# Value bias moved into the cross-attention output step, split load of the attention output, and batched router vector operations

A Trainium2 kernel in raw Bass, reviewed for correctness before it was run.

## The reference

~~~python
import numpy as np
import jax
import jax.numpy as jnp
def _softmax(x, axis=-1):
    return jax.nn.softmax(x, axis=axis)
def _gelu(x):
    return jax.nn.gelu(x, approximate=True)
def _silu(x):
    return jax.nn.silu(x)
def _sigmoid(x):
    return jax.nn.sigmoid(x)
def _layernorm(x, axis=-1, eps=1e-05):
    m = jnp.mean(x, axis=axis, keepdims=True)
    v = jnp.var(x, axis=axis, keepdims=True)
    return (x - m) / jnp.sqrt(v + eps)
def _scatter_add(tgt, idx, src, axis=0):
    return tgt.at[idx].add(src)
def _segment_sum(src, seg, n):
    return jax.ops.segment_sum(src, seg, n)
kernel_name = 'mk_perceiver_d1_seqx_r2_7343de'
def setup_inputs(seed: int=0):
    np.random.seed(seed)
    _w = jnp.asarray
    def _rec_inputs():
        import jax
        import jax.numpy as jnp
        _rk = jax.random.key(seed)
        x = -0.0002928 + 1 * jax.random.normal(jax.random.fold_in(_rk, 1), (16, 64, 512), jnp.float32)
        _lenS = 64 - jax.random.randint(jax.random.fold_in(_rk, 7), (16,), 0, max(1, 64 // 4) + 1, jnp.int32)
        _lenS2 = 1601 - jax.random.randint(jax.random.fold_in(_rk, 8), (16,), 0, max(1, 1601 // 4) + 1, jnp.int32)
        _ctx_1024P = jax.random.normal(jax.random.fold_in(_rk, 11), (16, 16, 512), jnp.float32)
        _ctx_1024c = jax.random.dirichlet(jax.random.fold_in(_rk, 511), 0.3 * jnp.ones((16,), jnp.float32), (16, 1601))
        _ctx_1024t = jnp.einsum('bsk,bkd->bsd', _ctx_1024c, _ctx_1024P)
        _ctx_1024t = _ctx_1024t * jax.lax.rsqrt(jnp.mean(jnp.square(_ctx_1024t)) + 1e-12) * 0.953939
        ctx_1024 = -1.39393e-06 + 0.999914 * (_ctx_1024t + 0.3 * jax.random.normal(jax.random.fold_in(_rk, 611), (16, 1601, 512), jnp.float32))
        return (x, ctx_1024)
    x, ctx_1024 = _rec_inputs()
    def _L0_xattn_setup():
        import jax, jax.numpy as jnp
        import numpy as np
        MODEL_DIM = 512
        NUM_HEADS = 16
        HEAD_DIM = MODEL_DIM // NUM_HEADS
        SCALE = HEAD_DIM ** (-0.5)
        key = jax.random.key(seed)
        ks = jax.random.split(key, 8)
        B, LQ, LC = (2, 1024, 1024)
        std = MODEL_DIM ** (-0.5)
        return {'query': jax.random.normal(ks[0], (B, LQ, MODEL_DIM), jnp.float32), 'context': jax.random.normal(ks[1], (B, LC, MODEL_DIM), jnp.float32), 'Wq': jax.random.normal(ks[2], (MODEL_DIM, MODEL_DIM), jnp.float32) * std, 'bq': jnp.zeros((MODEL_DIM,), jnp.float32), 'Wkv': jax.random.normal(ks[3], (MODEL_DIM, 2 * MODEL_DIM), jnp.float32) * std, 'bkv': jnp.zeros((2 * MODEL_DIM,), jnp.float32), 'Wout': jax.random.normal(ks[4], (MODEL_DIM, MODEL_DIM), jnp.float32) * std, 'bout': jnp.zeros((MODEL_DIM,), jnp.float32)}
    _L0_xattn_all = _L0_xattn_setup()
    _L0_xattn_in = {k: v for k, v in _L0_xattn_all.items() if k in ('Wq', 'bq', 'Wkv', 'bkv', 'Wout', 'bout')}
    del _L0_xattn_all
    def _L0_attn_setup():
        import jax, jax.numpy as jnp
        import numpy as np
        B, N, D = (2, 4096, 512)
        H = 16
        HD = D // H
        EPS = 1e-06
        def _feature_map(a):
            return jax.nn.elu(a) + 1.0
        key = jax.random.key(seed)
        ks = jax.random.split(key, 5)
        scale = 1.0 / np.sqrt(D)
        return {'x': jax.random.normal(ks[0], (B, N, D), dtype=jnp.float32), 'Wq': jax.random.normal(ks[1], (D, D), dtype=jnp.float32) * scale, 'Wk': jax.random.normal(ks[2], (D, D), dtype=jnp.float32) * scale, 'Wv': jax.random.normal(ks[3], (D, D), dtype=jnp.float32) * scale, 'Wo': jax.random.normal(ks[4], (D, D), dtype=jnp.float32) * scale}
    _L0_attn_all = _L0_attn_setup()
    _L0_attn_in = {k: v for k, v in _L0_attn_all.items() if k in ('Wq', 'Wk', 'Wv', 'Wo')}
    del _L0_attn_all
    def _L0_ffn_setup():
        import jax, jax.numpy as jnp
        import numpy as np
        HIDDEN = 512
        INTER = 1024
        NUM_EXPERTS = 8
        TOPK = 2
        STD = 0.02
        key = jax.random.key(seed)
        k1, k2, k3, k4 = jax.random.split(key, 4)
        return {'hidden_states': jax.random.normal(k1, (1, 1024, HIDDEN), dtype=jnp.float32), 'w1': jax.random.normal(k2, (NUM_EXPERTS, 2 * INTER, HIDDEN), dtype=jnp.float32) * STD, 'w2': jax.random.normal(k3, (NUM_EXPERTS, HIDDEN, INTER), dtype=jnp.float32) * STD, 'router_w': jax.random.normal(k4, (NUM_EXPERTS, HIDDEN), dtype=jnp.float32) * STD}
    _L0_ffn_all = _L0_ffn_setup()
    _L0_ffn_in = {k: v for k, v in _L0_ffn_all.items() if k in ('w1', 'w2', 'router_w')}
    del _L0_ffn_all
    return {'x': x, 'ctx_1024': ctx_1024, 'L0_xattn_Wq': _L0_xattn_in['Wq'], 'L0_xattn_bq': _L0_xattn_in['bq'], 'L0_xattn_Wkv': _L0_xattn_in['Wkv'], 'L0_xattn_bkv': _L0_xattn_in['bkv'], 'L0_xattn_Wout': _L0_xattn_in['Wout'], 'L0_xattn_bout': _L0_xattn_in['bout'], 'L0_attn_Wq': _L0_attn_in['Wq'], 'L0_attn_Wk': _L0_attn_in['Wk'], 'L0_attn_Wv': _L0_attn_in['Wv'], 'L0_attn_Wo': _L0_attn_in['Wo'], 'L0_ffn_w1': _L0_ffn_in['w1'], 'L0_ffn_w2': _L0_ffn_in['w2'], 'L0_ffn_router_w': _L0_ffn_in['router_w']}
def reference(x, ctx_1024, L0_xattn_Wq, L0_xattn_bq, L0_xattn_Wkv, L0_xattn_bkv, L0_xattn_Wout, L0_xattn_bout, L0_attn_Wq, L0_attn_Wk, L0_attn_Wv, L0_attn_Wo, L0_ffn_w1, L0_ffn_w2, L0_ffn_router_w):
    import jax
    import jax.numpy as jnp
    def _L0_xattn_ref(query, context, Wq, bq, Wkv, bkv, Wout, bout):
        import jax, jax.numpy as jnp
        import numpy as np
        MODEL_DIM = 512
        NUM_HEADS = 16
        HEAD_DIM = MODEL_DIM // NUM_HEADS
        SCALE = HEAD_DIM ** (-0.5)
        B, LQ, _ = query.shape
        LC = context.shape[1]
        H, D = (NUM_HEADS, HEAD_DIM)
        q = query @ Wq + bq
        kv = context @ Wkv + bkv
        kv = kv.reshape(B, LC, H, D, 2)
        k = jnp.transpose(kv[..., 0], (0, 2, 1, 3))
        v = jnp.transpose(kv[..., 1], (0, 2, 1, 3))
        q = jnp.transpose(q.reshape(B, LQ, H, D), (0, 2, 1, 3))
        scores = jnp.einsum('bhid,bhjd->bhij', q, k) * SCALE
        attn = jax.nn.softmax(scores, axis=-1)
        out = jnp.einsum('bhij,bhjd->bhid', attn, v)
        out = jnp.transpose(out, (0, 2, 1, 3)).reshape(B, LQ, H * D)
        return out @ Wout + bout
    def _L0_attn_ref(x, Wq, Wk, Wv, Wo):
        import jax, jax.numpy as jnp
        import numpy as np
        B, N, D = (2, 4096, 512)
        H = 16
        HD = D // H
        EPS = 1e-06
        def _feature_map(a):
            return jax.nn.elu(a) + 1.0
        b, n, d = x.shape
        q = _feature_map((x @ Wq.T).reshape(b, n, H, HD))
        k = _feature_map((x @ Wk.T).reshape(b, n, H, HD))
        v = (x @ Wv.T).reshape(b, n, H, HD)
        kv = jnp.einsum('bnhd,bnhm->bhdm', k, v)
        k_sum = k.sum(axis=1)
        numerator = jnp.einsum('bnhd,bhdm->bnhm', q, kv)
        denominator = jnp.einsum('bnhd,bhd->bnh', q, k_sum)[..., None]
        out = numerator / (denominator + EPS)
        out = out.reshape(b, n, d)
        return out @ Wo.T
    def _L0_ffn_ref(hidden_states, w1, w2, router_w):
        import jax, jax.numpy as jnp
        import numpy as np
        HIDDEN = 512
        INTER = 1024
        NUM_EXPERTS = 8
        TOPK = 2
        STD = 0.02
        orig_shape = hidden_states.shape
        dtype = hidden_states.dtype
        x = hidden_states.reshape(-1, orig_shape[-1])
        E = w1.shape[0]
        gating = x @ router_w.T
        probs = jax.nn.softmax(gating.astype(jnp.float32), axis=-1)
        topk_w, sel = jax.lax.top_k(probs, TOPK)
        topk_w = topk_w.astype(dtype)
        combine = (jax.nn.one_hot(sel, E, dtype=dtype) * topk_w[..., None]).sum(axis=1)
        h = jnp.einsum('td,eid->tei', x, w1)
        gate = jax.nn.silu(h[..., :INTER])
        y = h[..., INTER:] * gate
        out = jnp.einsum('tei,ehi,te->th', y, w2, combine)
        return out.reshape(orig_shape)
    x = x + _L0_xattn_ref(_layernorm(x, axis=-1), ctx_1024, L0_xattn_Wq, L0_xattn_bq, L0_xattn_Wkv, L0_xattn_bkv, L0_xattn_Wout, L0_xattn_bout)
    x = x + _L0_attn_ref(_layernorm(x, axis=-1), L0_attn_Wq, L0_attn_Wk, L0_attn_Wv, L0_attn_Wo)
    x = x + _L0_ffn_ref(_layernorm(x, axis=-1), L0_ffn_w1, L0_ffn_w2, L0_ffn_router_w)
    return x
_drawn_inputs = setup_inputs
def setup_inputs(seed=0):
    import zlib
    import numpy as np
    out = dict(_drawn_inputs(seed))
    spreads = {'L0_xattn_bq': (0.0, 0.377), 'L0_xattn_bkv': (0.0, 0.1), 'L0_xattn_bout': (0.0, 0.1)}
    factors = {'L0_attn_Wq': 7.692,
     'L0_attn_Wk': 4.494,
     'L0_ffn_w1': 3.458,
     'L0_ffn_w2': 3.347,
     'L0_ffn_router_w': 3.783}
    for name, (base, spread) in spreads.items():
        noise = np.random.default_rng([zlib.crc32(name.encode()), seed]).standard_normal(out[name].shape)
        drawn = base * np.exp(spread * noise) if base else spread * noise
        out[name] = jnp.asarray(drawn.astype(out[name].dtype))
    for name, factor in factors.items():
        out[name] = (out[name] * factor).astype(out[name].dtype)
    return out
~~~

## The kernel before

This version passed the check below.

Parts that the change does not touch are left out, as marked.

~~~python
from contextlib import ExitStack
import concourse.bass as bass
from concourse import mybir
F32 = mybir.dt.float32
F32R = mybir.dt.float32r
U32 = mybir.dt.uint32
I32 = mybir.dt.int32
ALU = mybir.AluOpType
ACT = mybir.ActivationFunctionType
AX = mybir.AxisListType
P = 128
B, LQ, D = 16, 64, 512
LC = 1601
H, HD = 16, 32
SCALE = HD ** -0.5
LN_EPS = 1e-5
LIN_EPS = 1e-6
NT = B * LQ
TT = NT // P
DT = D // P
PAIRS = H // 2
JT = -(-LC // P)
LC2 = LC + 1
CW = 256
CHUNKS = 6
CHUNK_W = [CW] * (CHUNKS - 1) + [LC2 - CW * (CHUNKS - 1)]
CHUNK_MAX = CHUNK_W[-1]
TAIL = LC - (JT - 1) * P
E, INTER = 8, 1024
IT = INTER // P
BANK = 512
BLOCK = 256
SLOTS = (2 * NT + E * (BLOCK - 1)) // BLOCK
RB = BLOCK // P
SLOTS_MIN = 2 * NT // BLOCK
PAIRS_MAX, PAIRS_MIN = (SLOTS - 2) // 2, (SLOTS_MIN - 2) // 2
SCRATCH = 4096
WC = 2
BEHIND = ["VKK", "VV", "VKK", "VV", "VKK", "VV", "VKV", "VVK"]
GAPS = 4
# ... lines 41 to 51 left out
UNITS, AT = plan_units()
NU = len(UNITS)
LAST_OF_CHUNK = [max(n for n, u in enumerate(UNITS) if u[1] == c) for c in range(CHUNKS)]
K_WHOLE = [UNITS.index(("K", CHUNKS - 1, p // 2)) for p in range(PAIRS)]
# ... lines 56 to 59 left out
def build(nc, x, ctx, wq, bq, wk, wv, bk, bv, wout, bout, lwq, lwk, lwv, lwo, router, w1, w2, out):
    q_parts = nc.dram_tensor("q_parts", (2, D, NT), F32, kind="Internal").ap()
    attn_t = nc.dram_tensor("attn_t", (D, NT), F32, kind="Internal").ap()
    rows_in = nc.dram_tensor("rows_in", (SLOTS * BLOCK, D), F32, kind="Internal").ap()
    rows_out = nc.dram_tensor("rows_out", (SLOTS * BLOCK, D), F32, kind="Internal").ap()
    with ExitStack() as whole:
        ident = whole.enter_context(nc.sbuf_tensor("ident", [P, P], F32))
        cross_attention(nc, ident, x, ctx, wq, bq, wk, wv, bk, q_parts, attn_t, rows_in, rows_out)
        x2 = whole.enter_context(nc.sbuf_tensor("x2", [P, TT, D], F32))
        weight = whole.enter_context(nc.sbuf_tensor("weight", [P, TT, 8], F32))
        place = whole.enter_context(nc.sbuf_tensor("place", [P, 2, TT], U32))
        slot_expert = whole.enter_context(nc.sbuf_tensor("slot_expert", [1, SLOTS + 1], I32))
        slot_pairs = whole.enter_context(nc.sbuf_tensor("slot_pairs", [1, 1], I32))
        linear_attention(nc, ident, x, attn_t, bv, wout, bout, lwq, lwk, lwv, lwo, router,
                         x2, weight, place, slot_expert, slot_pairs, rows_in)
        experts(nc, ident, x2, weight, place, slot_expert, slot_pairs, rows_in, rows_out, w1, w2, out)
def cross_attention(nc, ident, x, ctx, wq, bq, wk, wv, bk, q_parts, attn_t, rows_in, rows_out):
    with ExitStack() as mem:
        def sb(name, shape, dt=F32):
            return mem.enter_context(nc.sbuf_tensor(name, shape, dt))
        wk_hi = sb("wk_hi", [P, DT, D], F32R)
        wk_lo = sb("wk_lo", [P, DT, D], F32R)
        wv_hi = sb("wv_hi", [P, DT, D], F32R)
        wv_lo = sb("wv_lo", [P, DT, D], F32R)
        bk_sb = sb("bk_sb", [P, DT])
        queries(nc, ident, x, wq, bq, wk, wv, bk, wk_hi, wk_lo, wv_hi, wv_lo, bk_sb, q_parts)
        attend(nc, ident, ctx, wk_hi, wk_lo, wv_hi, wv_lo, bk_sb, q_parts, attn_t, rows_in, rows_out)
def queries(nc, ident, x, wq, bq, wk, wv, bk, wk_hi, wk_lo, wv_hi, wv_lo, bk_sb, q_parts):
    with ExitStack() as mem:
        def sb(name, shape, dt=F32):
            return mem.enter_context(nc.sbuf_tensor(name, shape, dt))
        def sem(name):
            return mem.enter_context(nc.semaphore(name))
        xs = sb("xs", [P, TT, D])
        xn = sb("xn", [P, TT, D])
        xn_t = sb("xn_t", [P, DT, NT])
        wq_sb = sb("wq_sb", [P, DT, D])
        wk_raw = sb("wk_raw", [P, DT, D])
# ... lines 98 to 102 left out
        rstd = sb("rstd", [P, TT])
        q_t = sb("q_t", [P, DT, NT])
        q_hi = sb("q_hi", [P, DT, NT], F32R)
        q_lo = sb("q_lo", [P, DT, NT], F32R)
        ps_t = [mem.enter_context(nc.psum_tensor(f"ps_t{i}", [P, DT, P], F32)) for i in range(2)]
        ps_q = [mem.enter_context(nc.psum_tensor(f"ps_q{i}", [P, BANK], F32)) for i in range(2)]
        x_loaded = [sem(f"x_loaded{i}") for i in range(4)]
        wq_loaded, bias_loaded = sem("wq_loaded"), sem("bias_loaded")
        wk_loaded, wv_loaded = sem("wk_loaded"), sem("wv_loaded")
        ident_zero, ident_made = sem("ident_zero"), sem("ident_made")
# ... lines 113 to 118 left out
        def _(sp):
            xv = x.rearrange("(t p) d -> p t d", p=P)
            for i in range(4):
                sp.dma_start(xs[:, 2 * i:2 * i + 2, :], xv[:, 2 * i:2 * i + 2, :]).then_inc(x_loaded[i], 16)
            sp.dma_start(wq_sb[:], wq.rearrange("(t p) n -> p t n", p=P)).then_inc(wq_loaded, 16)
            sp.dma_start(bq_sb[:], bq).then_inc(bias_loaded, 16)
            sp.dma_start(bk_sb[:], bk).then_inc(bias_loaded, 16)
            sp.dma_start(wk_raw[:], wk.rearrange("(t p) n -> p t n", p=P)).then_inc(wk_loaded, 16)
            sp.dma_start(wv_raw[:], wv.rearrange("(t p) n -> p t n", p=P)).then_inc(wv_loaded, 16)
            sp.wait_ge(q_hi_done, 1)
            sp.dma_start(q_parts[0].rearrange("(g p) n -> p g n", p=P), q_hi[:].bitcast(F32)).then_inc(q_stored, 16)
            sp.wait_ge(q_lo_done, 1)
            sp.dma_start(q_parts[1].rearrange("(g p) n -> p g n", p=P), q_lo[:].bitcast(F32)).then_inc(q_stored, 16)
            sp.wait_ge(q_stored, 32)
        @block.gpsimd
        def _(pool):
            nc.gpsimd.memset(ident[:], 0.0).then_inc(ident_zero, 1)
            pool.wait_ge(ident_zero, 1)
            nc.gpsimd.affine_select(out=ident[:], in_=ident[:], compare_op=ALU.not_equal, fill=1.0, base=0,
                                    pattern=[[-1, P]], channel_multiplier=1).then_inc(ident_made, 1)
            pool.wait_ge(wk_loaded, 16)
            pool.wait_ge(w_hi_done, 1)
            nc.gpsimd.tensor_tensor(wk_lo[:], wk_raw[:], wk_hi[:].bitcast(F32), ALU.subtract).then_inc(w_lo_done, 1)
            pool.wait_ge(wv_loaded, 16)
            pool.wait_ge(w_hi_done, 2)
            nc.gpsimd.tensor_tensor(wv_lo[:], wv_raw[:], wv_hi[:].bitcast(F32), ALU.subtract).then_inc(w_lo_done, 1)
        @block.vector
        def _(dve):
            for t in range(TT):
                dve.wait_ge(x_loaded[t // 2], 16)
                nc.vector.bn_stats(stats[:, t, :], xs[:, t, :]).then_inc(stats_done, 1)
                dve.wait_ge(stats_done, t + 1)
                nc.vector.bn_aggr(mean_var[:, t, :], stats[:, t, :]).then_inc(var_done, 1)
            dve.wait_ge(var_done, TT)
            nc.vector.tensor_scalar(std[:], mean_var[:, :, 1], LN_EPS, None, ALU.add).then_inc(var_done, 1)
            dve.wait_ge(std_done, 1)
            nc.vector.reciprocal(rstd[:], std[:]).then_inc(rstd_done, 1)
            dve.wait_ge(rstd_done, 1)
            for t in range(TT):
                nc.vector.tensor_scalar(xn[:, t, :], xs[:, t, :], mean_var[:, t, 0:1], rstd[:, t:t + 1],
                                        ALU.subtract, ALU.mult).then_inc(xn_done, 1)
            dve.wait_ge(wk_loaded, 16)
            nc.vector.tensor_copy(wk_hi[:], wk_raw[:]).then_inc(w_hi_done, 1)
            dve.wait_ge(wv_loaded, 16)
            nc.vector.tensor_copy(wv_hi[:], wv_raw[:]).then_inc(w_hi_done, 1)
            dve.wait_ge(q_copied, 2 * DT)
            nc.vector.tensor_copy(q_hi[:], q_t[:]).then_inc(q_hi_done, 1)
# ... lines 166 to 168 left out
        def _(act):
            act.wait_ge(var_done, TT + 1)
            nc.scalar.activation(std[:], std[:], ACT.Sqrt).then_inc(std_done, 1)
            for t in range(TT):
                act.wait_ge(transposed, t + 1)
                nc.scalar.copy(xn_t[:, :, t * P:(t + 1) * P], ps_t[t % 2][:]).then_inc(xnt_done, 1)
            act.wait_ge(bias_loaded, 32)
            for n in range(2 * DT):
                g, half = n // 2, n % 2
                act.wait_ge(q_done, n + 1)
                nc.scalar.activation(q_t[:, g, half * BANK:(half + 1) * BANK], ps_q[n % 2][:], ACT.Identity,
                                     bias=bq_sb[:, g:g + 1]).then_inc(q_copied, 1)
        @block.tensor
        def _(pe):
            pe.wait_ge(ident_made, 1)
            for t in range(TT):
# ... lines 185 to 187 left out
                for k in range(DT):
                    last = nc.tensor.transpose(ps_t[t % 2][:, k, :], xn[:, t, k * P:(k + 1) * P], ident[:])
                last.then_inc(transposed, 1)
            pe.wait_ge(xnt_done, TT)
# ... lines 192 to 194 left out
                if n >= 2:
                    pe.wait_ge(q_copied, n - 1)
                for k in range(DT):
                    last = nc.tensor.matmul(ps_q[n % 2][:], wq_sb[:, k, g * P:(g + 1) * P],
                                            xn_t[:, k, half * BANK:(half + 1) * BANK], start=(k == 0), stop=(k == DT - 1))
                last.then_inc(q_done, 1)
def attend(nc, ident, ctx, wk_hi, wk_lo, wv_hi, wv_lo, bk_sb, q_parts, attn_t, rows_in, rows_out):
    with ExitStack() as mem:
        def sb(name, shape, dt=F32):
            return mem.enter_context(nc.sbuf_tensor(name, shape, dt))
        def sem(name):
            return mem.enter_context(nc.semaphore(name))
        ctx_raw = [sb(f"ctx_raw{i}", [P, DT * CHUNK_MAX]) for i in range(2)]
# ... lines 208 to 211 left out
        k_parts = sb("k_parts", [P, LC2], F32R)
        v_parts = sb("v_parts", [P, JT, 2, 2 * HD], F32R)
        q_blocks = [sb(f"q_blocks{i}", [P, PAIRS // 2, 2, P], F32R) for i in range(2)]
        probs = [sb(f"probs{i}", [P, LC]) for i in range(2)]
# ... lines 216 to 219 left out
        row_inv = sb("row_inv", [P, 2])
        o_sum = sb("o_sum", [2 * HD, 2, P])
        o_t = sb("o_t", [P, DT, LQ])
        zeros = sb("zeros", [P, RB * P // 2])
        ps_s = mem.enter_context(nc.psum_tensor("ps_s", [P, 4 * BANK], F32))
        ps_kv = [mem.enter_context(nc.psum_tensor(f"ps_kv{i}", [P, BANK], F32)) for i in range(2)]
        ps_pt = mem.enter_context(nc.psum_tensor("ps_pt", [P, 4, P], F32))
        ps_o = mem.enter_context(nc.psum_tensor("ps_o", [P, 4, P], F32))
# ... lines 228 to 242 left out
        SC = [(c * BANK, min(BANK, LC2 - c * BANK)) for c in range(4)]
        TG = [list(range(g * 4, min(g * 4 + 4, JT))) for g in range(4)]
        NG = len(TG)
# ... lines 246 to 268 left out
        def _(sp):
# ... lines 270 to 286 left out
            def batch(b, par, kv):
                if not kv:
                    tail = rows_out[(2 * PAIRS_MIN + 3) * BLOCK:, :].rearrange("(p r) d -> p (r d)", p=P)
                    w = zeros.shape[1]
                    sp.dma_start(tail.rearrange("p (r c) -> p r c", c=w),
                                 zeros[:].unsqueeze(1).to_broadcast([P, tail.shape[1] // w, w])).then_inc(tail_zeroed, 16)
                for p in range(PAIRS):
                    if p == 1 and positive(b):
                        sp.wait_ge(o_done, PAIRS * b)
                        sp.dma_start(attn_t.rearrange("(g p) n -> p g n", p=P)[:, :, bass.ds((b - 1) * LQ, LQ)],
                                     o_t[:]).then_inc(o_stored, 16)
                    if kv:
                        for k in range(pieces * p // PAIRS, pieces * (p + 1) // PAIRS):
# ... lines 300 to 314 left out
            sp.wait_ge(o_done, PAIRS * B)
            sp.dma_start(attn_t.rearrange("(g p) n -> p g n", p=P)[:, :, (B - 1) * LQ:], o_t[:]).then_inc(o_stored, 16)
            sp.wait_ge(o_stored, 16 * B)
            sp.wait_ge(rows_zeroed, 16 * pieces * (B - 1))
# ... lines 319 to 367 left out
        def _(dve):
# ... lines 369 to 385 left out
            def outputs(n, p):
                s, g = p % 2, p // 2
                dve.wait_ge(pv_done, n + 1)
                for part in range(2):
                    nc.vector.tensor_reduce(o_sum[:, part, :], ps_o[64 * part:64 * part + 64, 0:2].rearrange("p h c -> p c h"),
                                            AX.X, ALU.add).then_inc(o_halves, 1)
                dve.wait_ge(o_halves, (n + 1) * 2)
                for e in range(2):
                    ins = nc.vector.tensor_tensor(o_t[64 * s + HD * e:64 * s + HD * e + HD, g, :],
                                                  o_sum[HD * e:HD * e + HD, 0, LQ * e:LQ * e + LQ],
                                                  o_sum[HD * e:HD * e + HD, 1, LQ * e:LQ * e + LQ], ALU.add)
                ins.then_inc(o_done, 1)
            def guard(n, p):
                q = p % 2
                dve.wait_ge(scores_done, n + 1)
                nc.vector.tensor_reduce(row_max[:, q:q + 1], ps_s[:, 0:LC], AX.X, ALU.max).then_inc(max_done, 1)
                dve.wait_ge(max_done, n + 1)
                nc.vector.tensor_scalar(neg_max[:, q:q + 1], row_max[:, q:q + 1], -SCALE, None, ALU.mult
                                        ).then_inc(neg_done, 1)
            def normalise(n, p):
# ... lines 406 to 408 left out
                dve.wait_ge(inv_done, n + 1)
                nc.vector.tensor_scalar(probs[q][:], probs[q][:], row_inv[:, q:q + 1], None, ALU.mult
                                        ).then_inc(probs_done, 1)
            def rest(n, g):
# ... lines 413 to 448 left out
        def _(act):
            def copy_unit(b, par, n):
# ... lines 451 to 456 left out
                if kind == "K":
                    w = CHUNK_W[c]
                    nc.scalar.activation(k_t[par][:, which, CW * c:CW * c + w], ps_kv[bank][:, 0:w], ACT.Identity,
                                         bias=bk_sb[:, which:which + 1]).then_inc(kv_copied, 1)
                else:
                    m = rows(which)
# ... lines 463 to 500 left out
        def _(pe):
# ... lines 502 to 550 left out
            def turn(n, q, g):
# ... lines 552 to 556 left out
                elif positive(n * NG + g):
                    pe.wait_ge(pt_lo_done, n * NG + [0, None, 1, 3][g])
                for i, j in enumerate(TG[g]):
                    m = rows(j)
# ... lines 561 to 578 left out
                    values(n)
                    beside(3)
            for u in range(NU):
                unit(0, 0, u)
            scores(0, 0)
            over_batches(pe, batch)
def linear_attention(nc, ident, x, attn_t, bv, wout, bout, lwq, lwk, lwv, lwo, router,
                     x2, weight, place, slot_expert, slot_pairs, rows_in):
    with ExitStack() as mem:
        def sb(name, shape, dt=F32):
            return mem.enter_context(nc.sbuf_tensor(name, shape, dt))
        def sem(name):
            return mem.enter_context(nc.semaphore(name))
        xs = sb("xs2", [P, TT, D])
        o_t = sb("o_t2", [P, DT, NT])
        xn = sb("xn2", [P, TT, D])
        xn_t = sb("xn_t2", [P, DT, NT])
        w_sb = {n: sb(f"{n}_sb", [P, DT, D]) for n in ("wout", "lwq", "lwk", "lwv", "lwo")}
        router_sb = sb("router_sb", [P, DT, E])
        bv_sb = sb("bv_sb", [P, DT])
        bout_sb = sb("bout_sb", [P, D])
        stats = sb("stats2", [P, TT, 6])
        mean_var = sb("mean_var2", [P, TT, 2])
        std = sb("std2", [P, TT])
        rstd = sb("rstd2", [P, TT])
        q_t = sb("lq_t", [P, DT, NT])
        k_f = sb("lk", [P, TT, D])
        low = [sb(f"low{i}", [P, BANK]) for i in range(2)]
# ... lines 607 to 614 left out
        att_t = [sb(f"att_t{i}", [P, DT, P]) for i in range(2)]
        logits = sb("logits", [P, TT, E])
        prob = sb("prob", [P, TT, E])
        top = weight
        top_at = sb("top_at", [P, TT, 8], U32)
# ... lines 620 to 637 left out
        ps = [mem.enter_context(nc.psum_tensor(f"ps_l{i}", [P, BANK], F32)) for i in range(4)]
        ps_kv = mem.enter_context(nc.psum_tensor("ps_lkv", [P, 2, BANK], F32))
        ps_heads = mem.enter_context(nc.psum_tensor("ps_lheads", [P, 2, BANK], F32))
        def norm_rows(eng, t, source_ready, source, sems):
            stats_done, aggr_done, var_done, std_done, rstd_done, xn_done = sems
            if t < TT:
# ... lines 644 to 647 left out
                eng.wait_ge(aggr_done, t + 1)
                nc.vector.tensor_scalar(std[:, t:t + 1], mean_var[:, t, 1:2], LN_EPS, None, ALU.add).then_inc(var_done, 1)
            if t >= 1:
                r = t - 1
                eng.wait_ge(std_done, r + 1)
                nc.vector.reciprocal(rstd[:, r:r + 1], std[:, r:r + 1]).then_inc(rstd_done, 1)
                eng.wait_ge(rstd_done, r + 1)
                nc.vector.tensor_scalar(xn[:, r, :], source[:, r, :], mean_var[:, r, 0:1], rstd[:, r:r + 1],
                                        ALU.subtract, ALU.mult).then_inc(xn_done, 1)
        with ExitStack() as stage:
            def sem(name):
                return stage.enter_context(nc.semaphore("c1_" + name))
            o_loaded, x_loaded, bias_loaded = sem("o_loaded"), sem("x_loaded"), sem("bias_loaded")
            w_loaded = {n: sem(f"{n}_loaded") for n in w_sb}
            router_loaded = sem("router_loaded")
            o_biased, x_biased, proj_done, x_added = sem("o_biased"), sem("x_biased"), sem("proj_done"), sem("x_added")
            norm_sems = [sem(n) for n in ("stats", "aggr", "var", "std", "rstd", "xn")]
            turned, xnt_done = sem("turned"), sem("xnt_done")
            block = stage.enter_context(nc.Block())
            @block.sync
            def _(sp):
                sp.dma_start(o_t[:], attn_t.rearrange("(g p) n -> p g n", p=P)).then_inc(o_loaded, 16)
                sp.dma_start(bv_sb[:], bv).then_inc(bias_loaded, 16)
                sp.dma_start(bout_sb[:], bout).then_inc(bias_loaded, 16)
                sp.dma_start(w_sb["wout"][:], wout.rearrange("(t p) n -> p t n", p=P)).then_inc(w_loaded["wout"], 16)
                sp.dma_start(xs[:], x.rearrange("(t p) d -> p t d", p=P)).then_inc(x_loaded, 16)
                for name, w in (("lwq", lwq), ("lwk", lwk), ("lwv", lwv), ("lwo", lwo)):
                    sp.dma_start(w_sb[name][:], w.rearrange("(t p) n -> p t n", p=P)).then_inc(w_loaded[name], 16)
                sp.dma_start(router_sb[:], router.rearrange("p (t e) -> p t e", t=DT)).then_inc(router_loaded, 16)
                for name in ("lwq", "lwk", "lwv", "lwo"):
                    sp.wait_ge(w_loaded[name], 16)
                sp.wait_ge(router_loaded, 16)
            @block.scalar
            def _(act):
                act.wait_ge(o_loaded, 16)
                act.wait_ge(bias_loaded, 32)
                for g in range(DT):
                    nc.scalar.activation(o_t[:, g, :], o_t[:, g, :], ACT.Identity, bias=bv_sb[:, g:g + 1]
                                         ).then_inc(o_biased, 1)
                for t in range(TT + 1):
                    if t < TT:
                        act.wait_ge(norm_sems[2], t + 1)
                        nc.scalar.activation(std[:, t:t + 1], std[:, t:t + 1], ACT.Sqrt).then_inc(norm_sems[3], 1)
                    if t >= 1:
                        act.wait_ge(turned, t)
                        nc.scalar.copy(xn_t[:, :, (t - 1) * P:t * P],
                                       ps[2 + (t - 1) % 2][:].rearrange("p (k c) -> p k c", k=DT)).then_inc(xnt_done, 1)
            @block.vector
            def _(dve):
                dve.wait_ge(x_loaded, 16)
                dve.wait_ge(bias_loaded, 32)
                for t in range(TT):
                    nc.vector.tensor_tensor(xs[:, t, :], xs[:, t, :], bout_sb[:], ALU.add).then_inc(x_biased, 1)
                def ready(t):
                    dve.wait_ge(proj_done, t + 1)
                    dve.wait_ge(x_biased, t + 1)
                    nc.vector.tensor_tensor(x2[:, t, :], ps[t % 2][:], xs[:, t, :], ALU.add).then_inc(x_added, 1)
                    dve.wait_ge(x_added, t + 1)
                for t in range(TT + 1):
                    norm_rows(dve, t, ready, x2, norm_sems)
            @block.tensor
            def _(pe):
                pe.wait_ge(o_biased, DT)
                pe.wait_ge(w_loaded["wout"], 16)
                for t in range(TT + 2):
                    if t < TT:
                        if t >= 2:
                            pe.wait_ge(x_added, t - 1)
                        for g in range(DT):
                            last = nc.tensor.matmul(ps[t % 2][:], o_t[:, g, t * P:(t + 1) * P], w_sb["wout"][:, g, :],
                                                    start=(g == 0), stop=(g == DT - 1))
                        last.then_inc(proj_done, 1)
                    if t >= 2:
                        r = t - 2
# ... lines 722 to 724 left out
                        for k in range(DT):
                            last = nc.tensor.transpose(ps[2 + r % 2][:, k * P:(k + 1) * P], xn[:, r, k * P:(k + 1) * P],
                                                       ident[:])
                        last.then_inc(turned, 1)
        with ExitStack() as stage:
            def sem(name):
                return stage.enter_context(nc.semaphore("c2_" + name))
# ... lines 732 to 740 left out
            NF = 2 * TT
# ... lines 742 to 745 left out
            KV, HEADS, ATT_T, PROJ, TURN = 1, 2, 3, 4, 6
# ... lines 747 to 751 left out
            def _(pe):
# ... lines 753 to 764 left out
                for t in range(TT + TURN):
# ... lines 766 to 813 left out
                    if 0 <= r < TT:
                        pe.wait_ge(att_copied, r + 1)
                        if r >= 1:
                            pe.wait_ge(x_added, r)
                        for g in range(DT):
                            last = nc.tensor.matmul(ps_proj[:], att_t[r % 2][:, g, :], w_sb["lwo"][:, g, :],
                                                    start=(g == 0), stop=(g == DT - 1))
                        last.then_inc(proj_done, 1)
                    r = t - TURN
                    if 0 <= r < TT:
# ... lines 824 to 832 left out
            def _(dve):
# ... lines 834 to 844 left out
                for n in range(NF + 1):
                    if n < NF:
                        dve.wait_ge(made, n + 1)
                        if n >= 2:
                            dve.wait_ge(expo_done, n - 1)
                        nc.vector.tensor_scalar(low[n % 2][:], ps_map[n % 4], 0.0, None, ALU.min).then_inc(low_done, 1)
                    if n >= 1:
                        r = n - 1
                        dve.wait_ge(expo_done, r + 1)
                        nc.vector.scalar_tensor_tensor(out=mapped_to(r), in0=ps_map[r % 4], scalar=0.0,
                                                       in1=expo[r % 2][:], op0=ALU.max, op1=ALU.add).then_inc(mapped, 1)
                def ready(t):
                    dve.wait_ge(proj_done, t + 1)
                    nc.vector.tensor_tensor(x2[:, t, :], ps_proj[:], x2[:, t, :], ALU.add).then_inc(x_added, 1)
                    dve.wait_ge(x_added, t + 1)
                dve.wait_ge(consts_done, 1)
                for t in range(TT + TURN):
                    r = t - KV
                    if 0 <= r < TT:
# ... lines 864 to 870 left out
                        nc.vector.tensor_tensor(
                            kv_blocks[r % 2][:, :, :, P:].rearrange("p g b c -> p (g b) c"),
                            head_of[:].unsqueeze(1).to_broadcast([P, 2 * DT, DT]),
                            ps_ks[:, 0:2 * DT].unsqueeze(2).to_broadcast([P, 2 * DT, DT]), ALU.mult).then_inc(blocks_done, 1)
                    r = t - HEADS
                    if 0 <= r < TT:
# ... lines 877 to 894 left out
            def _(act):
# ... lines 896 to 901 left out
                for t in range(TT + TURN):
# ... lines 903 to 911 left out
                    if 0 <= r < TT:
                        act.wait_ge(att_turned, r + 1)
                        if r >= 2:
                            act.wait_ge(proj_done, r - 1)
                        nc.scalar.copy(att_t[r % 2][:], ps_turn[:].rearrange("p (k c) -> p k c", k=DT)
                                       ).then_inc(att_copied, 1)
# ... lines 918 to 930 left out
        with ExitStack() as stage:
            def sem(name):
                return stage.enter_context(nc.semaphore("c3_" + name))
# ... lines 934 to 952 left out
            def _(dve):
                dve.wait_ge(gated, 1)
                nc.vector.tensor_reduce(small[:, 0, :], ps[2][:, 0:TT * E].rearrange("p (t e) -> p t e", t=TT), AX.X,
                                        ALU.max).then_inc(gmax_done, 1)
                dve.wait_ge(gmax_done, 1)
                nc.vector.tensor_scalar(small[:, 1, :], small[:, 0, :], -1.0, None, ALU.mult).then_inc(gneg_done, 1)
                dve.wait_ge(gexp_done, TT)
                nc.vector.reciprocal(small[:, 3, :], small[:, 2, :]).then_inc(ginv_done, 1)
                dve.wait_ge(ginv_done, 1)
                for t in range(TT):
                    nc.vector.tensor_scalar(prob[:, t, :], logits[:, t, :], small[:, 3, t:t + 1], None, ALU.mult
                                            ).then_inc(prob_done, 1)
                for t in range(TT):
                    dve.wait_ge(prob_done, t + 1)
                    nc.vector.max(top[:, t, :], prob[:, t, :]).then_inc(top_done, 1)
                    dve.wait_ge(top_done, t + 1)
                    nc.vector.max_index(top_at[:, t, :], top[:, t, :], prob[:, t, :]).then_inc(at_done, 1)
                dve.wait_ge(at_done, TT)
                nc.vector.tensor_copy(top_f[:], top_at[:]).then_inc(atf_done, 1)
                dve.wait_ge(atf_done, 1)
                for t in range(TT):
                    for k in range(2):
                        nc.vector.tensor_scalar(picked[:, k, t, :], lane[:], top_f[:, t, k:k + 1], None,
                                                ALU.is_equal).then_inc(picked_done, 1)
                dve.wait_ge(picked_done, 2 * TT)
                nc.vector.tensor_tensor(chosen[:], picked[:, 0], picked[:, 1], ALU.add).then_inc(chosen_done, 1)
                steps = [0]
                def then(ins):
                    steps[0] += 1
                    ins.then_inc(step, 1)
                    dve.wait_ge(step, steps[0])
                then(nc.vector.memset(count[:, 0, :], 0.0))
                then(nc.vector.memset(end[:, 0:1], 0.0))
                dve.wait_ge(ranked, 1)
                for t in range(TT):
                    then(nc.vector.tensor_tensor(count[:, t + 1, :], ps[1][:, t * E:(t + 1) * E], count[:, t, :], ALU.add))
                then(nc.vector.tensor_scalar(blocks[:], count[:, TT, :], 0.0, None, ALU.is_gt))
                for j in range(1, NT // BLOCK):
                    then(nc.vector.scalar_tensor_tensor(out=blocks[:], in0=count[:, TT, :], scalar=float(BLOCK * j),
                                                        in1=blocks[:], op0=ALU.is_gt, op1=ALU.add))
                for e in range(E):
                    then(nc.vector.tensor_tensor(end[:, e + 1:e + 2], end[:, e:e + 1], blocks[:, e:e + 1], ALU.add))
                then(nc.vector.tensor_scalar(first[:], end[:, 0:E], float(BLOCK), None, ALU.mult))
                then(nc.vector.tensor_tensor(rank[:], ps[0][:, 0:TT * E].rearrange("p (t e) -> p t e", t=TT),
                                             count[:, 0:TT, :], ALU.add))
                then(nc.vector.tensor_tensor(rank[:], rank[:], first[:].unsqueeze(1).to_broadcast([P, TT, E]), ALU.add))
                for k in range(2):
                    then(nc.vector.tensor_tensor(at[:, k], rank[:], picked[:, k], ALU.mult))
# ... lines 1001 to 1012 left out
            def _(pool):
# ... lines 1014 to 1020 left out
                for t in range(TT):
                    for k in range(2):
                        nc.gpsimd.indirect_dma_start(
                            out=rows_in, out_offset=bass.IndirectOffsetOnAxis(ap=place[:, k, t:t + 1], axis=0),
                            in_=xn[:, t, :], in_offset=None).then_inc(dispatched, 16)
                pool.wait_ge(dispatched, 16 * 2 * TT)
            @block.scalar
            def _(act):
                act.wait_ge(gneg_done, 1)
                for t in range(TT):
                    nc.scalar.activation(logits[:, t, :], ps[2][:, t * E:(t + 1) * E], ACT.Exp, bias=small[:, 1, t:t + 1],
                                         accum_out=small[:, 2, t:t + 1]).then_inc(gexp_done, 1)
def experts(nc, ident, x2, weight, place, slot_expert, slot_pairs, rows_in, rows_out, w1, w2, out):
    with ExitStack() as mem:
        def sb(name, shape, dt=F32):
            return mem.enter_context(nc.sbuf_tensor(name, shape, dt))
        def sem(name):
            return mem.enter_context(nc.semaphore("e_" + name))
        RAW = 4
        TAKEN = 4
# ... lines 1041 to 1055 left out
        ps_up = [mem.enter_context(nc.psum_tensor(f"ps_up{i}", [P, 2, BLOCK], F32)) for i in range(4)]
        ps_r = [mem.enter_context(nc.psum_tensor(f"ps_r{i}", [P, DT, P], F32)) for i in range(2)]
        ps_d = [mem.enter_context(nc.psum_tensor(f"ps_d{i}", [P, D], F32)) for i in range(2)]
# ... lines 1059 to 1069 left out
        AHEAD = 2
# ... lines 1071 to 1110 left out
        def _(pool):
# ... lines 1112 to 1118 left out
            for r in range(RB):
                pool.wait_ge(down_stored[r], 16 * (end + 1))
            nc.gpsimd.tensor_tensor(stored_mark[:], ident[:, 0:1], ident[:, 1:2], ALU.subtract).then_inc(all_stored, 1)
            pool.wait_ge(all_stored, 1)
            for t in range(TT):
# ... lines 1124 to 1131 left out
        def _(act):
# ... lines 1133 to 1152 left out
            def store_down(s, r):
# ... lines 1154 to 1157 left out
                act.wait_ge(down_free, RB * s + r + 1 + RB)
                act.dma_start(rows_out[bass.ds(s * BLOCK + r * P, P), :], down[:, r, :]).then_inc(down_stored[r], 16)
            def slot(s, par, turn, last):
                first = isinstance(s, int) and s == 0
# ... lines 1162 to 1192 left out
        def _(dve):
# ... lines 1194 to 1227 left out
            for t in range(TT):
                for k in range(2):
# ... lines 1230 to 1233 left out
                    nc.vector.scalar_tensor_tensor(out=x2[:, t, :], in0=taken[n % TAKEN][:], scalar=weight[:, t, k:k + 1],
                                                   in1=x2[:, t, :], op0=ALU.mult, op1=ALU.add).then_inc(weighed, 1)
        @block.tensor
        def _(pe):
# ... lines 1238 to 1245 left out
            def up(s, par, u):
# ... lines 1247 to 1258 left out
                last.then_inc(up_done, 1)
            def down_part(s, par, part):
                r, k0 = part * RB // IT, part * RB % IT
                if part == 0:
# ... lines 1263 to 1285 left out
_OUT = "out_dram"
def kernel(x, ctx_1024, L0_xattn_Wq, L0_xattn_bq, L0_xattn_Wkv, L0_xattn_bkv, L0_xattn_Wout, L0_xattn_bout,
# ... lines 1288 to 1290 left out
    from concourse.bass_utils import run_bass_kernel_spmd
    def by_partition(v):
        return np.asarray(v).reshape(DT, P).T
    ctx = np.zeros((B + 1, DT, P, LC2), np.float32)
    ctx[:B, :, :, :LC] = np.asarray(ctx_1024).transpose(0, 2, 1).reshape(B, DT, P, LC)
    ctx = np.concatenate([ctx[:, :, :, c * CW:c * CW + CHUNK_W[c]].transpose(0, 2, 1, 3).reshape(B + 1, P, -1)
                          for c in range(CHUNKS)], axis=2)
    wkv = np.asarray(L0_xattn_Wkv).reshape(D, D, 2)
    bkv = np.asarray(L0_xattn_bkv).reshape(D, 2)
    w1 = np.asarray(L0_ffn_w1).reshape(E, 2, IT, P, DT, P).transpose(0, 2, 5, 4, 1, 3).reshape(E, IT, P, DT * 2 * P)
    w2 = np.asarray(L0_ffn_w2).reshape(E, D, IT // WC, WC, P).transpose(0, 2, 4, 3, 1).reshape(E, IT // WC, P, WC * D)
    arrays = {
        "x": np.asarray(x).reshape(NT, D),
        "ctx": ctx,
        "wq": L0_xattn_Wq, "bq": by_partition(L0_xattn_bq),
        "wk": wkv[:, :, 0], "wv": wkv[:, :, 1], "bk": by_partition(bkv[:, 0]), "bv": by_partition(bkv[:, 1]),
        "wout": L0_xattn_Wout, "bout": np.broadcast_to(np.asarray(L0_xattn_bout), (P, D)),
        "lwq": np.asarray(L0_attn_Wq).T, "lwk": np.asarray(L0_attn_Wk).T,
        "lwv": np.asarray(L0_attn_Wv).T, "lwo": np.asarray(L0_attn_Wo).T,
        "router": np.asarray(L0_ffn_router_w).reshape(E, DT, P).transpose(2, 1, 0).reshape(P, DT * E),
        "w1": w1, "w2": w2,
    }
    arrays = {f"{n}_dram": np.ascontiguousarray(a) for n, a in arrays.items()}
    nc = bacc.Bacc("TRN2", target_bir_lowering=False, num_devices=1, dynamic_dma_scratch_size=SCRATCH)
    args = [nc.dram_tensor(n, a.shape, F32, kind="ExternalInput").ap() for n, a in arrays.items()]
    args.append(nc.dram_tensor(_OUT, (NT, D), F32, kind="ExternalOutput").ap())
    names = [n[:-5] for n in arrays] + ["out"]
    build(nc, **dict(zip(names, args)))
    r = run_bass_kernel_spmd(nc, [arrays], core_ids=[0])
    return r.results[0][_OUT].reshape(B, LQ, D)
~~~

## The change

The value bias is now added where each pair's two half sums are joined on the Vector engine, using a per-pair `[64, 8]` bias tile. The separate ScalarE pass over the whole attention output at the start of the linear-attention stage therefore goes away. That output is loaded in four column parts with one semaphore each, so the output projection can start on the first part while the rest arrive. In the router, per-tile scalings and comparisons become single broadcast `tensor_tensor` instructions, which cuts the Vector instruction count.

~~~diff
--- before.py
+++ after.py
@@ -63,29 +63,30 @@
     rows_in = nc.dram_tensor("rows_in", (SLOTS * BLOCK, D), F32, kind="Internal").ap()
     rows_out = nc.dram_tensor("rows_out", (SLOTS * BLOCK, D), F32, kind="Internal").ap()
     with ExitStack() as whole:
         ident = whole.enter_context(nc.sbuf_tensor("ident", [P, P], F32))
-        cross_attention(nc, ident, x, ctx, wq, bq, wk, wv, bk, q_parts, attn_t, rows_in, rows_out)
+        cross_attention(nc, ident, x, ctx, wq, bq, wk, wv, bk, bv, q_parts, attn_t, rows_in, rows_out)
         x2 = whole.enter_context(nc.sbuf_tensor("x2", [P, TT, D], F32))
         weight = whole.enter_context(nc.sbuf_tensor("weight", [P, TT, 8], F32))
         place = whole.enter_context(nc.sbuf_tensor("place", [P, 2, TT], U32))
         slot_expert = whole.enter_context(nc.sbuf_tensor("slot_expert", [1, SLOTS + 1], I32))
         slot_pairs = whole.enter_context(nc.sbuf_tensor("slot_pairs", [1, 1], I32))
-        linear_attention(nc, ident, x, attn_t, bv, wout, bout, lwq, lwk, lwv, lwo, router,
+        linear_attention(nc, ident, x, attn_t, wout, bout, lwq, lwk, lwv, lwo, router,
                          x2, weight, place, slot_expert, slot_pairs, rows_in)
         experts(nc, ident, x2, weight, place, slot_expert, slot_pairs, rows_in, rows_out, w1, w2, out)
-def cross_attention(nc, ident, x, ctx, wq, bq, wk, wv, bk, q_parts, attn_t, rows_in, rows_out):
+def cross_attention(nc, ident, x, ctx, wq, bq, wk, wv, bk, bv, q_parts, attn_t, rows_in, rows_out):
     with ExitStack() as mem:
         def sb(name, shape, dt=F32):
             return mem.enter_context(nc.sbuf_tensor(name, shape, dt))
         wk_hi = sb("wk_hi", [P, DT, D], F32R)
         wk_lo = sb("wk_lo", [P, DT, D], F32R)
         wv_hi = sb("wv_hi", [P, DT, D], F32R)
         wv_lo = sb("wv_lo", [P, DT, D], F32R)
         bk_sb = sb("bk_sb", [P, DT])
-        queries(nc, ident, x, wq, bq, wk, wv, bk, wk_hi, wk_lo, wv_hi, wv_lo, bk_sb, q_parts)
-        attend(nc, ident, ctx, wk_hi, wk_lo, wv_hi, wv_lo, bk_sb, q_parts, attn_t, rows_in, rows_out)
-def queries(nc, ident, x, wq, bq, wk, wv, bk, wk_hi, wk_lo, wv_hi, wv_lo, bk_sb, q_parts):
+        bv_sb = sb("bv_sb", [2 * HD, PAIRS])
+        queries(nc, ident, x, wq, bq, wk, wv, bk, bv, wk_hi, wk_lo, wv_hi, wv_lo, bk_sb, bv_sb, q_parts)
+        attend(nc, ident, ctx, wk_hi, wk_lo, wv_hi, wv_lo, bk_sb, bv_sb, q_parts, attn_t, rows_in, rows_out)
+def queries(nc, ident, x, wq, bq, wk, wv, bk, bv, wk_hi, wk_lo, wv_hi, wv_lo, bk_sb, bv_sb, q_parts):
     with ExitStack() as mem:
         def sb(name, shape, dt=F32):
             return mem.enter_context(nc.sbuf_tensor(name, shape, dt))
         def sem(name):
@@ -122,8 +123,9 @@
                 sp.dma_start(xs[:, 2 * i:2 * i + 2, :], xv[:, 2 * i:2 * i + 2, :]).then_inc(x_loaded[i], 16)
             sp.dma_start(wq_sb[:], wq.rearrange("(t p) n -> p t n", p=P)).then_inc(wq_loaded, 16)
             sp.dma_start(bq_sb[:], bq).then_inc(bias_loaded, 16)
             sp.dma_start(bk_sb[:], bk).then_inc(bias_loaded, 16)
+            sp.dma_start(bv_sb[:], bv).then_inc(bias_loaded, 16)
             sp.dma_start(wk_raw[:], wk.rearrange("(t p) n -> p t n", p=P)).then_inc(wk_loaded, 16)
             sp.dma_start(wv_raw[:], wv.rearrange("(t p) n -> p t n", p=P)).then_inc(wv_loaded, 16)
             sp.wait_ge(q_hi_done, 1)
             sp.dma_start(q_parts[0].rearrange("(g p) n -> p g n", p=P), q_hi[:].bitcast(F32)).then_inc(q_stored, 16)
@@ -171,9 +173,9 @@
             nc.scalar.activation(std[:], std[:], ACT.Sqrt).then_inc(std_done, 1)
             for t in range(TT):
                 act.wait_ge(transposed, t + 1)
                 nc.scalar.copy(xn_t[:, :, t * P:(t + 1) * P], ps_t[t % 2][:]).then_inc(xnt_done, 1)
-            act.wait_ge(bias_loaded, 32)
+            act.wait_ge(bias_loaded, 48)
             for n in range(2 * DT):
                 g, half = n // 2, n % 2
                 act.wait_ge(q_done, n + 1)
                 nc.scalar.activation(q_t[:, g, half * BANK:(half + 1) * BANK], ps_q[n % 2][:], ACT.Identity,
@@ -197,9 +199,9 @@
                 for k in range(DT):
                     last = nc.tensor.matmul(ps_q[n % 2][:], wq_sb[:, k, g * P:(g + 1) * P],
                                             xn_t[:, k, half * BANK:(half + 1) * BANK], start=(k == 0), stop=(k == DT - 1))
                 last.then_inc(q_done, 1)
-def attend(nc, ident, ctx, wk_hi, wk_lo, wv_hi, wv_lo, bk_sb, q_parts, attn_t, rows_in, rows_out):
+def attend(nc, ident, ctx, wk_hi, wk_lo, wv_hi, wv_lo, bk_sb, bv_sb, q_parts, attn_t, rows_in, rows_out):
     with ExitStack() as mem:
         def sb(name, shape, dt=F32):
             return mem.enter_context(nc.sbuf_tensor(name, shape, dt))
         def sem(name):
@@ -390,11 +392,12 @@
                     nc.vector.tensor_reduce(o_sum[:, part, :], ps_o[64 * part:64 * part + 64, 0:2].rearrange("p h c -> p c h"),
                                             AX.X, ALU.add).then_inc(o_halves, 1)
                 dve.wait_ge(o_halves, (n + 1) * 2)
                 for e in range(2):
-                    ins = nc.vector.tensor_tensor(o_t[64 * s + HD * e:64 * s + HD * e + HD, g, :],
-                                                  o_sum[HD * e:HD * e + HD, 0, LQ * e:LQ * e + LQ],
-                                                  o_sum[HD * e:HD * e + HD, 1, LQ * e:LQ * e + LQ], ALU.add)
+                    own = slice(HD * e, HD * e + HD)
+                    ins = nc.vector.scalar_tensor_tensor(
+                        out=o_t[64 * s + HD * e:64 * s + HD * e + HD, g, :], in0=o_sum[own, 0, LQ * e:LQ * e + LQ],
+                        scalar=bv_sb[own, p:p + 1], in1=o_sum[own, 1, LQ * e:LQ * e + LQ], op0=ALU.add, op1=ALU.add)
                 ins.then_inc(o_done, 1)
             def guard(n, p):
                 q = p % 2
                 dve.wait_ge(scores_done, n + 1)
@@ -581,9 +584,9 @@
             for u in range(NU):
                 unit(0, 0, u)
             scores(0, 0)
             over_batches(pe, batch)
-def linear_attention(nc, ident, x, attn_t, bv, wout, bout, lwq, lwk, lwv, lwo, router,
+def linear_attention(nc, ident, x, attn_t, wout, bout, lwq, lwk, lwv, lwo, router,
                      x2, weight, place, slot_expert, slot_pairs, rows_in):
     with ExitStack() as mem:
         def sb(name, shape, dt=F32):
             return mem.enter_context(nc.sbuf_tensor(name, shape, dt))
@@ -594,9 +597,8 @@
         xn = sb("xn2", [P, TT, D])
         xn_t = sb("xn_t2", [P, DT, NT])
         w_sb = {n: sb(f"{n}_sb", [P, DT, D]) for n in ("wout", "lwq", "lwk", "lwv", "lwo")}
         router_sb = sb("router_sb", [P, DT, E])
-        bv_sb = sb("bv_sb", [P, DT])
         bout_sb = sb("bout_sb", [P, D])
         stats = sb("stats2", [P, TT, 6])
         mean_var = sb("mean_var2", [P, TT, 2])
         std = sb("std2", [P, TT])
@@ -656,21 +658,25 @@
                                         ALU.subtract, ALU.mult).then_inc(xn_done, 1)
         with ExitStack() as stage:
             def sem(name):
                 return stage.enter_context(nc.semaphore("c1_" + name))
-            o_loaded, x_loaded, bias_loaded = sem("o_loaded"), sem("x_loaded"), sem("bias_loaded")
+            o_loaded = [sem(f"o_loaded{i}") for i in range(4)]
+            x_loaded, bias_loaded = sem("x_loaded"), sem("bias_loaded")
             w_loaded = {n: sem(f"{n}_loaded") for n in w_sb}
             router_loaded = sem("router_loaded")
-            o_biased, x_biased, proj_done, x_added = sem("o_biased"), sem("x_biased"), sem("proj_done"), sem("x_added")
+            x_biased, proj_done, x_added = sem("x_biased"), sem("proj_done"), sem("x_added")
             norm_sems = [sem(n) for n in ("stats", "aggr", "var", "std", "rstd", "xn")]
             turned, xnt_done = sem("turned"), sem("xnt_done")
             block = stage.enter_context(nc.Block())
             @block.sync
             def _(sp):
-                sp.dma_start(o_t[:], attn_t.rearrange("(g p) n -> p g n", p=P)).then_inc(o_loaded, 16)
-                sp.dma_start(bv_sb[:], bv).then_inc(bias_loaded, 16)
-                sp.dma_start(bout_sb[:], bout).then_inc(bias_loaded, 16)
                 sp.dma_start(w_sb["wout"][:], wout.rearrange("(t p) n -> p t n", p=P)).then_inc(w_loaded["wout"], 16)
+                for i in range(4):
+                    part = slice(i * NT // 4, (i + 1) * NT // 4)
+                    sp.dma_start(o_t[:, :, part], attn_t.rearrange("(g p) n -> p g n", p=P)[:, :, part]
+                                 ).then_inc(o_loaded[i], 16)
+                    if i == 0:
+                        sp.dma_start(bout_sb[:], bout).then_inc(bias_loaded, 16)
                 sp.dma_start(xs[:], x.rearrange("(t p) d -> p t d", p=P)).then_inc(x_loaded, 16)
                 for name, w in (("lwq", lwq), ("lwk", lwk), ("lwv", lwv), ("lwo", lwo)):
                     sp.dma_start(w_sb[name][:], w.rearrange("(t p) n -> p t n", p=P)).then_inc(w_loaded[name], 16)
                 sp.dma_start(router_sb[:], router.rearrange("p (t e) -> p t e", t=DT)).then_inc(router_loaded, 16)
@@ -678,13 +684,8 @@
                     sp.wait_ge(w_loaded[name], 16)
                 sp.wait_ge(router_loaded, 16)
             @block.scalar
             def _(act):
-                act.wait_ge(o_loaded, 16)
-                act.wait_ge(bias_loaded, 32)
-                for g in range(DT):
-                    nc.scalar.activation(o_t[:, g, :], o_t[:, g, :], ACT.Identity, bias=bv_sb[:, g:g + 1]
-                                         ).then_inc(o_biased, 1)
                 for t in range(TT + 1):
                     if t < TT:
                         act.wait_ge(norm_sems[2], t + 1)
                         nc.scalar.activation(std[:, t:t + 1], std[:, t:t + 1], ACT.Sqrt).then_inc(norm_sems[3], 1)
@@ -694,9 +695,9 @@
                                        ps[2 + (t - 1) % 2][:].rearrange("p (k c) -> p k c", k=DT)).then_inc(xnt_done, 1)
             @block.vector
             def _(dve):
                 dve.wait_ge(x_loaded, 16)
-                dve.wait_ge(bias_loaded, 32)
+                dve.wait_ge(bias_loaded, 16)
                 for t in range(TT):
                     nc.vector.tensor_tensor(xs[:, t, :], xs[:, t, :], bout_sb[:], ALU.add).then_inc(x_biased, 1)
                 def ready(t):
                     dve.wait_ge(proj_done, t + 1)
@@ -706,12 +707,12 @@
                 for t in range(TT + 1):
                     norm_rows(dve, t, ready, x2, norm_sems)
             @block.tensor
             def _(pe):
-                pe.wait_ge(o_biased, DT)
                 pe.wait_ge(w_loaded["wout"], 16)
                 for t in range(TT + 2):
                     if t < TT:
+                        pe.wait_ge(o_loaded[t * 4 // TT], 16)
                         if t >= 2:
                             pe.wait_ge(x_added, t - 1)
                         for g in range(DT):
                             last = nc.tensor.matmul(ps[t % 2][:], o_t[:, g, t * P:(t + 1) * P], w_sb["wout"][:, g, :],
@@ -958,24 +959,23 @@
                 nc.vector.tensor_scalar(small[:, 1, :], small[:, 0, :], -1.0, None, ALU.mult).then_inc(gneg_done, 1)
                 dve.wait_ge(gexp_done, TT)
                 nc.vector.reciprocal(small[:, 3, :], small[:, 2, :]).then_inc(ginv_done, 1)
                 dve.wait_ge(ginv_done, 1)
+                nc.vector.tensor_tensor(prob[:], logits[:], small[:, 3, :].unsqueeze(2).to_broadcast([P, TT, E]),
+                                        ALU.mult).then_inc(prob_done, 1)
+                dve.wait_ge(prob_done, 1)
                 for t in range(TT):
-                    nc.vector.tensor_scalar(prob[:, t, :], logits[:, t, :], small[:, 3, t:t + 1], None, ALU.mult
-                                            ).then_inc(prob_done, 1)
-                for t in range(TT):
-                    dve.wait_ge(prob_done, t + 1)
                     nc.vector.max(top[:, t, :], prob[:, t, :]).then_inc(top_done, 1)
                     dve.wait_ge(top_done, t + 1)
                     nc.vector.max_index(top_at[:, t, :], top[:, t, :], prob[:, t, :]).then_inc(at_done, 1)
                 dve.wait_ge(at_done, TT)
                 nc.vector.tensor_copy(top_f[:], top_at[:]).then_inc(atf_done, 1)
                 dve.wait_ge(atf_done, 1)
-                for t in range(TT):
-                    for k in range(2):
-                        nc.vector.tensor_scalar(picked[:, k, t, :], lane[:], top_f[:, t, k:k + 1], None,
-                                                ALU.is_equal).then_inc(picked_done, 1)
-                dve.wait_ge(picked_done, 2 * TT)
+                for k in range(2):
+                    nc.vector.tensor_tensor(picked[:, k], lane[:].unsqueeze(1).to_broadcast([P, TT, E]),
+                                            top_f[:, :, k:k + 1].to_broadcast([P, TT, E]), ALU.is_equal
+                                            ).then_inc(picked_done, 1)
+                dve.wait_ge(picked_done, 2)
                 nc.vector.tensor_tensor(chosen[:], picked[:, 0], picked[:, 1], ALU.add).then_inc(chosen_done, 1)
                 steps = [0]
                 def then(ins):
                     steps[0] += 1
@@ -1302,9 +1302,9 @@
     arrays = {
         "x": np.asarray(x).reshape(NT, D),
         "ctx": ctx,
         "wq": L0_xattn_Wq, "bq": by_partition(L0_xattn_bq),
-        "wk": wkv[:, :, 0], "wv": wkv[:, :, 1], "bk": by_partition(bkv[:, 0]), "bv": by_partition(bkv[:, 1]),
+        "wk": wkv[:, :, 0], "wv": wkv[:, :, 1], "bk": by_partition(bkv[:, 0]), "bv": bkv[:, 1].reshape(PAIRS, 2 * HD).T,
         "wout": L0_xattn_Wout, "bout": np.broadcast_to(np.asarray(L0_xattn_bout), (P, D)),
         "lwq": np.asarray(L0_attn_Wq).T, "lwk": np.asarray(L0_attn_Wk).T,
         "lwv": np.asarray(L0_attn_Wv).T, "lwo": np.asarray(L0_attn_Wo).T,
         "router": np.asarray(L0_ffn_router_w).reshape(E, DT, P).transpose(2, 1, 0).reshape(P, DT * E),
~~~

## The check

The check is the build for the chip, then a run in the instruction-level simulator with its race detector on. The run must end, and the outputs must be finite and agree with the reference within bounds. The ways it can end:

A. it passes
B. a data race: two accesses to the same memory (SBUF, PSUM or DRAM) that nothing orders, a PSUM bank conflict among them
C. a semaphore race: a wait that different increments can meet, or an increment or clear that is not ordered with a wait and can change what the wait sees
D. deadlock or hang: instructions wait on each other for ever, whether the build finds the cycle, the simulator stops, or the run times out
E. NaN or inf turns up in an output or on the way
F. wrong values: finite, but they differ from the reference by more than the check allows
G. a read of memory that was never written or still holds another tile's data, or an access out of bounds
H. the build refuses the kernel: no space, an operand or instruction that the hardware rules do not allow, or a check of the builder such as low-precision accumulation
I. the chip stops the program with an error

## The review, before the run

**Bias layout.** `o_t` partition `64*s + 32*e + d` in group `g = p // 2` is model column `128*g + 64*s + 32*e + d = 64*p + 32*e + d`. The host passes `bkv[:, 1].reshape(PAIRS, 2 * HD).T`, so `bv_sb[32*e + d, p]` holds exactly that column. The probabilities are scaled by `row_inv` beforehand, so adding the bias once after the value product is right. The old ScalarE addition is removed, so the bias is not applied twice.

**The new instruction.** `in0`, `scalar` and `in1` all start at partition `32*e`, which satisfies the same-quadrant rule on the Trainium skill page "VectorE: DVE Perf Modes". Shapes are `[32, 64]` for the tensors and `[32, 1]` for the scalar. The keyword form matches other `scalar_tensor_tensor` calls in the kernel.

**Index `p`.** A hidden caller passing -1 for the previous batch's last pair would give `s = 1, g = -1`. `bv_sb[own, p:p + 1]` would become the empty slice `-1:0`. The callers are not shown, though a value in 0..7 is the natural form. This place deserves the least trust.

**`bv_sb` ordering.** The DMA is written in `queries` and read by DVE in `attend`. Three DMAs raise `bias_loaded` to 48, and `act.wait_ge(bias_loaded, 48)` needs all of them. The block boundary then orders DVE, as it already does for `ident`, which GpSimd makes and PE reads. The tile lives in `cross_attention`, outside both callees' stacks.

**Space.** `bv_sb` costs 32 bytes per partition during `attend`. The 4096-byte scratch and the 512-byte `zeros` suggest that memory is managed closely, and some allocations are not shown. A refusal is possible but would need almost no slack. The stage-2 `bv_sb` is removed, so there is no duplicate name.

**c1 loads.** The parts are columns `256*i` to `256*(i+1)`. Tile `t` reads columns `128*t` to `128*(t+1)` and waits `o_loaded[t * 4 // TT]`, which is `t // 2` for `TT = 8`. Each part semaphore receives one increment of 16 and is waited at 16. `attn_t` is complete, because `attend` ends with `sp.wait_ge(o_stored, 16 * B)`.

`bias_loaded` now carries only `bout`, and DVE waits 16. `wout` is still waited for by PE. Every DMA in this block has a waiter before the block ends. No engine writes `o_t` in c1 any more, so dropping `o_biased` loses no ordering. PSUM reuse is still held by `x_added`.

**Progress in c1.** ACT starts by waiting for `norm_sems[2]`, which DVE raises after `proj_done`. PE needs only DMAs for `t = 0` and `t = 1`, then `x_added`. No cycle appears.

**Router scaling.** `small[:, 3, :].unsqueeze(2)` is `[P, TT, 1]`, broadcast to match `logits`. `gexp_done` at `TT` and `ginv_done` at 1 order both inputs. `prob_done` now gets one increment and is waited at 1 before any `max`. The product is the same fp32 multiplication.

**Expert masks.** `picked[:, k]` is `[P, TT, E]`. `lane` is broadcast over tiles, and `top_f[:, :, k:k + 1]` over experts. Two increments of `picked_done` meet a wait for 2. A hidden wait for the old totals (`TT` or `2 * TT`) on another engine would hang. The visible design hands over later signals such as `chosen_done`, and `prob` and `picked` have only visible DVE readers.

**Numerics.** `(a + bv) + b` replaces `(a + b) + bv`, which differs only in the last fp32 bits. A near tie in the top-2 routing could flip a token, but this is unlikely. No new division or unwritten read appears, and all 64 by 8 entries of `bv_sb` are loaded.

Chances: A 88%, B 2%, C 1%, D 2%, E 0.5%, F 2%, G 1%, H 3%, I 0.5%.
Forecast: A.

## The result

The version passed the check.

## Which parts matter

Each of these was run through the same check:

- the change without its part at lines 962 to 1306 (from `for t in range(TT):`) of the kernel before: gave wrong values ("output 0 (16, 64, 512): relative error 3.296e-01 (under 2e-2 is asked for); farthest at (12, 38, 413): 5.061630725860596 for -2.4585180282592773")

## Why

The pass covers the whole change. One run with a part left out bears on the host line and the router edits together.

**The bias layout, host side against tile side.** In `outputs`, the output row is `64 * s + HD * e + d` of group `g`, with `s, g = p % 2, p // 2`. That is model column 128g + 64s + 32e + d = 64p + 32e + d. The tile is `sb("bv_sb", [2 * HD, PAIRS])`, and `bkv[:, 1].reshape(PAIRS, 2 * HD).T` puts column 64p + r at row r, column p. So `bv_sb[own, p:p + 1]` is the right bias.

The run that leaves out the part at lines 962 to 1306 takes away this host line together with the router edits. It gave "relative error 3.296e-01". The router code it restores is the form that passed before, with its own matching counts. The host array then goes back to `by_partition`, 128 by 4, loaded into a 64 by 8 tile. Both hold 512 elements, and the run reported wrong values rather than a refusal. If the copy pairs elements in order, row 0 column 1 receives model column 128 where 64 is needed.

**When the bias is read.** Three DMAs raise `bias_loaded` to 48, and ACT has `act.wait_ge(bias_loaded, 48)` ahead of the activations that raise `q_copied`. DVE then waits on `q_copied` for `2 * DT`, before any of its work in `attend`. So DVE is ordered behind the load by semaphores alone. With the wait left at 32, increments of all three transfers could have met it before `bq_sb` was complete (not run). The Trainium skill page "DMA: Bandwidth & Descriptors" describes that mixing of partial increments.

**The split load.** Part i covers columns 256i to 256i + 255. Tiles 0 to 7 wait on parts 0, 0, 1, 1, 2, 2, 3, 3 by `o_loaded[t * 4 // TT]`, and tile t reads columns 128t to 128t + 127. Each semaphore gets one increment of 16. ACT no longer writes `o_t` in this stage, so for `o_t` PE needs only the loads and loses nothing with `o_biased`.

**The other counts.** `bias_loaded` of the c1 stage now has one DMA, and DVE waits for 16. At the old 32 DVE would never have gone on (not run). `picked_done` gets two increments and is waited at 2. `prob_done` gets one and is waited at 1. The old waits of 16 and t + 1 would have hung (not run).

**The arithmetic.** The sum is now (a + bias) + b, so only rounding differs. The old ScalarE addition is gone, so the bias is added once. `picked` and `prob` hold the same values as before, by broadcast.

**What is not settled.** The run with a part left out does not separate the host line from the router edits, nor does it explain the size of the error. No run isolates the split load or the changed wait values. The pass shows that space sufficed, but not by how much.

## On a chip

No chip run is shown, so timing and the effect of rounding on near ties in the top-2 choice stay open. For the new bias instruction, the code starts both SBUF inputs and the scalar at partition 32e. By the Trainium skill page "VectorE: DVE Perf Modes", it is therefore not an instruction with inputs in different quadrants, the kind that can hang with a later one.

## The review in hindsight

The review forecast a pass and was right. The deciding step was its first one, "`bv_sb[32*e + d, p]` holds exactly that column", worked out from both the host reshape and the output partition. The run that takes the host line away together with the router edits gave wrong values, which agrees with the weight put there.

It gave its least trust to the index `p`, on the chance of a caller passing -1. The pass counts against that fear, since those callers were in the version that was run.

One argument was weaker than it needed to be: "The block boundary then orders DVE" was argued from how `ident` is handled. A full chain stands in the code: `act.wait_ge(bias_loaded, 48)`, then the activations raising `q_copied`, then `dve.wait_ge(q_copied, 2 * DT)`. The conclusion was the same.

## What to carry to other kernels

When a per-column constant moves to another point of a kernel, derive its index from the output partition there and compare it with the host array element by element. An equal element count is no safeguard: the run without the host line and the router edits left a 128 by 4 array feeding a 64 by 8 tile and ended in wrong values, not a refusal. When transfers are added to or taken from a semaphore, or many instructions become one, recount every wait on it against the new total.
